# A change to a kernel

A Trainium2 kernel in Tile. Each change is traced through the code before it is run; then its result is given, and at the end why.

## The inputs

From the reference program:

~~~python
kernel_name = 'mk_gps_d4_gnn_r32_a7efb1'
~~~

The reference program's inputs, by name, type and shape:

~~~text
x: float32 [3125, 256]
src: int32 [50000]
dst: int32 [50000]
edge_attr_32: float32 [50000, 32]
edge_type_4: int32 [50000]
edge_weight: float32 [50000]
L0_gnn_self_W: float32 [256, 256]
L0_gnn_self_b: float32 [256]
L0_gnn_rel_W: float32 [4, 256, 256]
L0_mix_W_qk: float32 [2, 256, 256]
L0_mix_b_qk: float32 [2, 256]
L0_mix_W_v: float32 [256, 256]
L0_mix_b_v: float32 [256]
L0_mix_gamma: float32 [256]
L0_mix_beta: float32 [256]
L0_ffn_gate_w: float32 [256, 8]
L0_ffn_gate_b: float32 [8]
L0_ffn_w1: float32 [8, 256, 1024]
L0_ffn_b1: float32 [8, 1024]
L0_ffn_w2: float32 [8, 1024, 256]
L0_ffn_b2: float32 [8, 256]
L1_gnn_lin_W: float32 [256, 256]
L1_gnn_att_src: float32 [4, 64]
L1_gnn_att_dst: float32 [4, 64]
L1_gnn_lin_edge_W: float32 [256, 32]
L1_gnn_att_edge: float32 [4, 64]
L1_gnn_bias: float32 [256]
L1_mix_kln_weight: float32 [8, 1, 32]
L1_mix_kln_bias: float32 [8, 1, 32]
L1_mix_vln_weight: float32 [8, 1, 32]
L1_mix_vln_bias: float32 [8, 1, 32]
L1_ffn_Wr: float32 [256, 8]
L1_ffn_br: float32 [8]
L1_ffn_W1: float32 [8, 256, 512]
L1_ffn_b1: float32 [8, 512]
L1_ffn_W2: float32 [8, 512, 256]
L1_ffn_b2: float32 [8, 256]
L1_ffn_gamma: float32 [256]
L1_ffn_beta: float32 [256]
L2_gnn_W: float32 [256, 256]
L2_gnn_bias: float32 [256]
L2_gnn_gamma: float32 [256]
L2_gnn_beta: float32 [256]
L2_mix_t: float32 [4]
L2_mix_w_qkv: float32 [256, 384]
L2_mix_mem_kv: float32 [2, 4, 32, 4]
L2_mix_w_out: float32 [128, 256]
L2_mix_b_out: float32 [256]
L2_mix_g_out: float32 [256]
L2_mix_g_pre: float32 [256]
L2_ffn_router_w1: float32 [256, 128]
L2_ffn_router_b1: float32 [128]
L2_ffn_router_w2: float32 [128, 6]
L2_ffn_router_b2: float32 [6]
L2_ffn_expert_w1: float32 [6, 256, 256]
L2_ffn_expert_b1: float32 [6, 256]
L2_ffn_expert_w2: float32 [6, 256, 256]
L2_ffn_expert_b2: float32 [6, 256]
L2_ffn_expert_w3: float32 [6, 256, 256]
L2_ffn_expert_b3: float32 [6, 256]
L3_gnn_W_l: float32 [256, 256]
L3_gnn_b_l: float32 [256]
L3_gnn_W_r: float32 [256, 256]
L3_gnn_gamma: float32 [256]
L3_gnn_beta: float32 [256]
L3_mix_ln1_g: float32 [256]
L3_mix_ln1_b: float32 [256]
L3_mix_Wx: float32 [256, 256]
L3_mix_bx: float32 [256]
L3_mix_Wq: float32 [32, 4]
L3_mix_Wk: float32 [32, 4]
L3_mix_Wv: float32 [32, 32]
L3_mix_Wo: float32 [256, 256]
L3_mix_bo: float32 [256]
L3_mix_ln2_g: float32 [256]
L3_mix_ln2_b: float32 [256]
L3_mix_W1: float32 [256, 1024]
L3_mix_b1: float32 [1024]
L3_mix_W2: float32 [1024, 256]
L3_mix_b2: float32 [256]
L3_ffn_W_gat: float32 [256, 16]
L3_ffn_att_src: float32 [4, 4]
L3_ffn_att_dst: float32 [4, 4]
L3_ffn_b_gat: float32 [16]
L3_ffn_ln_gamma: float32 [16]
L3_ffn_ln_beta: float32 [16]
L3_ffn_W1: float32 [4, 256, 512]
L3_ffn_b1: float32 [4, 512]
L3_ffn_W2: float32 [4, 512, 256]
L3_ffn_b2: float32 [4, 256]
L3_ffn_edge_index: int32 [2, 32768]
~~~

## The kernel

This version passes the check below. Parts that the changes do not touch are left out, as marked.

~~~python
import numpy as np
import concourse.bass as bass
import concourse.tile as tile
from concourse import mybir
from concourse.masks import make_identity
F32 = mybir.dt.float32
BF16 = mybir.dt.bfloat16
I32 = mybir.dt.int32
AF = mybir.ActivationFunctionType
OP = mybir.AluOpType
AX = mybir.AxisListType
PSUM = bass.MemoryType.PSUM
ENGINES = [e for e in mybir.EngineType if e != mybir.EngineType.Unassigned]
DRAM = bass.MemoryType.DRAM
P = 128
N = 3125
T = 25
# ... lines 18 to 21 left out
C1 = -(-E1 // P)
E2 = 32768
C2 = E2 // P
# ... lines 25 to 31 left out
CAP = 489
AHEAD = 12
HALO = 40
CB = 16
RING = 35
T2 = 16
BIG = 2.0 ** 100
def rows(t):
# ... lines 40 to 45 stand in the diff
    for g in gens:
        for v in g:
            yield v
def drive(*gens):
    live = list(gens)
    while live:
        for g in list(live):
            for _ in range(g[1]):
# ... lines 54 to 58 left out
def beside(main, *others):
    for i, _ in enumerate(main):
# ... lines 61 to 67 left out
class Net:
    def __init__(self, tc, a, out):
# ... lines 70 to 72 left out
        self.one_hots = 8
        self.pump = None
    def ps(self, n=512, name="mm", parts=P):
        return self.psum.tile([P, 512], F32, name=name)[:parts, :n]
    def mm(self, out, pairs):
        last = len(pairs) - 1
        for i, (l, r) in enumerate(pairs):
            m = self.nc.tensor.matmul(out, l, r, start=(i == 0), stop=(i == last))
            if self.pump is not None:
                self.pump.after(m.ins, out.free_size())
    def evac(self, out, in_):
        self.flip ^= 1
        if self.flip:
            self.nc.scalar.copy(out, in_)
# ... lines 87 to 92 left out
    def rowb(self, pool, name, ap=None):
        ap = self.a[name] if ap is None else ap
        n = int(np.prod(ap.shape))
        return self.load(pool, "rb_" + name, bcast_rows(ap, n), [P, n])
    def row1(self, pool, name, ap=None):
        ap = self.a[name] if ap is None else ap
# ... lines 99 to 113 left out
    def ln_rows(self, pool, src, dst, name, n=T):
        mv, rs = self.stats(pool, src, n, name)
        for t in range(n):
            self.nc.vector.tensor_scalar(dst(t), src(t), mv[:, t, 0:1], rs[:, t:t + 1],
                                         op0=OP.subtract, op1=OP.mult)
    def transpose_group(self, src, dst, t0, n):
        for k in range(2):
# ... lines 121 to 124 left out
            self.evac(dst[:, k, t0 * P:(t0 + n) * P], p)
    def norm_tiles(self, t0, n):
# ... lines 127 to 132 left out
        for t in tl:
            nc.vector.tensor_scalar(self.xn[:, t, :], self.x[:, t, :], mv[:, t, 0:1], rs[:, t:t + 1],
                                    op0=OP.subtract, op1=OP.mult)
# ... lines 136 to 169 left out
        full = list(shape)
# ... lines 171 to 174 left out
        nc.vector.tensor_reduce(mx, s, axis=AX.X, op=OP.max)
        nc.vector.tensor_tensor(oh, s, mx[:, :, None].to_broadcast(full), op=OP.is_lt)
        nc.vector.scalar_tensor_tensor(oh, oh, float(e), iota, op0=OP.mult, op1=OP.add)
        nc.vector.tensor_reduce(ix, oh, axis=AX.X, op=OP.min)
# ... lines 179 to 201 left out
    def softmax_last(self, pool, s, full, name, scale=None):
# ... lines 203 to 205 left out
        nc.vector.tensor_reduce(m, s, axis=AX.X, op=OP.max)
        nc.vector.tensor_sub(s, s, b)
        nc.scalar.activation(s, s, AF.Exp)
        nc.vector.tensor_reduce(m, s, axis=AX.X, op=OP.add)
# ... lines 210 to 215 left out
        full = [P, T, e]
# ... lines 217 to 222 left out
    def block_mask(self, pool, name, parts, cols, pw, cw, c0=0):
# ... lines 224 to 228 left out
        base = pw * (c0 // cw)
# ... lines 230 to 234 left out
    def edges(self, pool, src, dst, nch, name):
# ... lines 236 to 240 left out
        g["dstf"] = pool.tile([P, nch], F32, name=name + "dstf")
        nc.vector.tensor_copy(g["dstf"], g["dst"])
# ... lines 243 to 245 left out
        self.nc.tensor.transpose(p, g["dstf"][:, c:c + 1].to_broadcast([P, P]), self.ident)
        return p
    def edge_rank(self, g, pool, deg=None):
# ... lines 249 to 251 left out
        if deg is not None:
            lo = pool.tile([P, n], I32, name="lo")
            hi = pool.tile([P, n], I32, name="hi")
            lof = pool.tile([P, n], F32, name="lof")
            hif = pool.tile([P, n], F32, name="hif")
            nc.vector.tensor_scalar(lo, g["dst"], 127, None, op0=OP.bitwise_and)
            nc.vector.tensor_scalar(hi, g["dst"], 7, None, op0=OP.logical_shift_right)
            nc.vector.tensor_copy(lof, lo)
            nc.vector.tensor_copy(hif, hi)
            pd = self.ps(T, name="acc")
        for c in range(n):
            p = self.dst_row(g, c)
            junk = pool.tile([P, P], F32, name="junk", bufs=3)
            nc.vector.scalar_tensor_tensor(junk, p, g["dstf"][:, c:c + 1], self.tri, op0=OP.is_equal,
                                           op1=OP.mult, accum_out=rank[:, c:c + 1])
            if deg is not None:
                l = pool.tile([P, P], BF16, name="ohl", bufs=3)
                h = pool.tile([P, T], BF16, name="ohh", bufs=3)
                nc.vector.tensor_scalar(l, self.iota_row, lof[:, c:c + 1], None, op0=OP.is_equal)
                nc.vector.tensor_scalar(h, self.iota_row[:, :T], hif[:, c:c + 1], None, op0=OP.is_equal)
                nc.tensor.matmul(pd, l, h, start=(c == 0), stop=(c == n - 1))
            yield
        if deg is not None:
            nc.vector.tensor_copy(deg, pd)
        nc.vector.tensor_scalar(rank, rank, 0.5, 8192.0, op0=OP.is_gt, op1=OP.mult)
        nc.vector.tensor_add(g["idx"], rank, g["dstf"])
    def gather(self, pool, name, table, idx, w, bufs):
        t = pool.tile([P, w], F32, name=name, bufs=bufs)
        self.nc.gpsimd.indirect_dma_start(out=t, out_offset=None, in_=table,
                                          in_offset=bass.IndirectOffsetOnAxis(ap=idx, axis=0))
        return t
    def scatter(self, table, idx, src, op=None):
        kw = {} if op is None else {"compute_op": op}
        return self.nc.gpsimd.indirect_dma_start(out=table, out_offset=bass.IndirectOffsetOnAxis(ap=idx, axis=0),
# ... lines 286 to 297 left out
    def zero_tables(self, name, n=NT):
        ts = []
        z = self.zeros[:, None, :].to_broadcast([P, T, D])
        for i in range(n):
            t = self.dram.tile([NP, D], F32, name=f"{name}{i}")
            self.nc.sync.dma_start(t.rearrange("(p a) f -> p a f", p=P), z)
            ts.append(t)
        return ts
    def seg_sum(self, pool, g, table, gidx, weight, ts):
        nc = self.nc
        n = g["n"]
        G, S = {}, {}
        for i in range(n + LAG + 1):
# ... lines 311 to 313 left out
            if 0 <= c < n:
                p = self.dst_row(g, c)
                e = pool.tile([P, P], F32, name="E", bufs=3)
                if weight is None:
                    nc.vector.tensor_scalar(e, p, g["dstf"][:, c:c + 1], None, op0=OP.is_equal)
                else:
                    nc.vector.tensor_scalar(e, p, g["dstf"][:, c:c + 1], weight[:, c:c + 1],
                                            op0=OP.is_equal, op1=OP.mult)
                pm = self.ps(D, name="g")
                nc.tensor.matmul(pm, e, G.pop(c), start=True, stop=True)
                S[c] = pool.tile([P, D], F32, name="S", bufs=NT + 2)
                nc.scalar.copy(S[c], pm)
            c -= 1
            if c >= 0:
                self.scatter(ts[c % NT], g["idx"][:, c:c + 1], S.pop(c), OP.add)
            yield
    def one_hot(self, pool, g, c, weight=None):
        ts = near(c, g["tiles"])
        w = len(ts) * P
        e = pool.tile([P, 2 * P], F32, name="E", bufs=self.one_hots)
        if weight is None:
            self.nc.vector.tensor_scalar(e[:, :w], self.iota2[:, :w], g["dl"][:, c:c + 1], None, op0=OP.is_equal)
        else:
            self.nc.vector.tensor_scalar(e[:, :w], self.iota2[:, :w], g["dl"][:, c:c + 1], weight[:, c:c + 1],
                                         op0=OP.is_equal, op1=OP.mult)
        return [(t, e[:, j * P:(j + 1) * P]) for j, t in enumerate(ts)]
    def to_tiles(self, pool, g, c, rows_c, A, w, close, weight=None):
        for t, e in self.one_hot(pool, g, c, weight):
            first = c == 0 or t not in near(c - 1, g["tiles"])
            last = c == g["n"] - 1 or t not in near(c + 1, g["tiles"])
            if first:
                A[t] = self.ps(w, name="seg")
# ... lines 346 to 351 stand in the diff
        w = D + count
        ring = [pool.tile([P, w], F32, name=f"G{i}") for i in range(ahead + 4)]
        if count:
            for r in ring:
                nc.vector.memset(r[:, D:], 1.0)
        A = {}
        for i in range(n + ahead):
            if i < n:
                nc.gpsimd.indirect_dma_start(out=ring[i % len(ring)][:, :D], out_offset=None, in_=table,
# ... lines 361 to 367 stand in the diff
        for i, t in enumerate(ts):
            v = t.rearrange("(t p) f -> p t f", p=P)[:, t0:t0 + n, :]
            if i == 0:
                nc.sync.dma_start(out, v)
            else:
                w = pool.tile([P, 5, D], F32, name="tsum", bufs=4)
                nc.sync.dma_start(w[:, :n], v)
                nc.vector.tensor_add(out, out, w[:, :n])
    def gat_tables(self, name, pool, proj, ss, sd, d):
# ... lines 377 to 394 left out
        ts = []
        for i in range(NTG):
            t = self.dram.tile([NP, w], F32, name=f"{name}acc{i}")
            nc.sync.dma_start(t.rearrange("(t p) f -> p t f", p=P), rest if i else first)
            ts.append(t)
        return src_t, ts
    def gat(self, pool, g, tables, d, eatt=None):
        nc = self.nc
        src_t, ts = tables
        n = g["n"]
        wp, wa = 4 * d + 4, 4 * (d + 1)
        full = [P, 4, d + 1]
        heads = lambda ap: ap.rearrange("p (h f) -> p h f", h=4)
        G, CUR, ATT, E, PEN, PA, MC, PM, S = ({} for _ in range(9))
        def scores(c):
            att = ATT[c] = pool.tile([P, 4], F32, name="att", bufs=4)
            nc.vector.tensor_add(att, G[c][:, 4 * d:], CUR[c][:, wa + 4:])
            if eatt is not None:
# ... lines 413 to 415 left out
            pa = PA[c] = self.ps(name="ga")
            for h in range(4):
                nc.tensor.transpose(pa[:, h * P:(h + 1) * P], att[:, h:h + 1].to_broadcast([P, P]), self.ident)
            e = E[c] = pool.tile([P, P], F32, name="E", bufs=3)
            nc.vector.tensor_scalar(e, pd, g["dstf"][:, c:c + 1], None, op0=OP.is_equal)
            pen = PEN[c] = pool.tile([P, P], F32, name="pen", bufs=3)
            nc.scalar.activation(pen, e, AF.Identity, bias=self.neg, scale=HI)
        def messages(c):
            am = pool.tile([P, 4, P], F32, name="am", bufs=2)
            nc.vector.tensor_tensor(am, heads(PA.pop(c)), PEN.pop(c)[:, None, :].to_broadcast([P, 4, P]), op=OP.add)
            mc = MC[c] = pool.tile([P, 4], F32, name="mc", bufs=4)
            nc.vector.tensor_reduce(mc, am, axis=AX.X, op=OP.max)
            att = ATT.pop(c)
# ... lines 429 to 431 left out
            nc.vector.tensor_mul(msg[:, :, :d], heads(G.pop(c)[:, :4 * d]),
                                 msg[:, :, d:d + 1].to_broadcast([P, 4, d]))
            pm = PM[c] = self.ps(wa, name="gm")
            nc.tensor.matmul(pm, E.pop(c), msg.rearrange("p h f -> p (h f)"), start=True, stop=True)
        def fold(c):
            cur, mc = CUR.pop(c), MC.pop(c)
            new = S[c] = pool.tile([P, wa + 8], F32, name="S", bufs=4)
            ab = pool.tile([P, 2, 4], F32, name="ab", bufs=3)
            nc.scalar.copy(new[:, wa + 4:], cur[:, wa + 4:])
# ... lines 441 to 446 left out
            nc.vector.tensor_mul(v, heads(PM.pop(c)), ab[:, 1, :, None].to_broadcast(full))
# ... lines 448 to 453 left out
        for i in range(n + LAG + 5):
# ... lines 455 to 457 left out
            if 0 <= c < n:
                CUR[c] = self.gather(pool, "cur", ts[c % NTG], g["dst"][:, c:c + 1], wa + 8, 8)
# ... lines 460 to 478 left out
        full = [P, n, 4, d + 1]
# ... lines 480 to 563 left out
    def rows_of(self, pool, pos, n, place):
        nc = self.nc
        ti = pool.tile([P, n], I32, name="so_ti")
        lo = pool.tile([P, n], F32, name="so_lo")
# ... lines 568 to 572 left out
        nc.vector.scalar_tensor_tensor(place, lo, float(n), pos, op0=OP.mult, op1=OP.add)
# ... lines 574 to 582 left out
    def by_source(self, pool, table):
# ... lines 584 to 587 left out
        g["dl"] = pool.tile([P, C1], F32, name="e3dl")
        nc.vector.tensor_copy(g["src"], v[:, :, 0])
        with self.tc.tile_pool(name="bs", bufs=1) as tmp:
            lo = self.first_nodes(tmp, self.sixteenths(tmp, "bs", 13))
            nc.vector.tensor_sub(g["dl"], v[:, :, 1], lo)
# ... lines 593 to 607 left out
    def first_edges(self, idx, deg):
        with self.tc.tile_pool(name="fe", bufs=1) as pool:
# ... lines 610 to 613 left out
    def breaks(self, pool, dlin, n):
# ... lines 615 to 622 left out
        with self.tc.tile_pool(name="br", bufs=1) as tmp:
# ... lines 624 to 643 left out
        ps = [self.ps(4 * per) for _ in range(4)]
# ... lines 645 to 653 left out
    def gat_near(self, pool, g, table, pre, pen, d, close):
# ... lines 655 to 658 left out
        ring = pool.tile([P, RING, 4, f], F32, name="ring")
# ... lines 660 to 662 left out
        def spans(c0, c1):
            while c0 < c1:
                e = min(c1, c0 - c0 % RING + RING)
                yield c0, e, ring[:, c0 % RING:c0 % RING + e - c0]
                c0 = e
        def batch(b):
            c0 = b * CB
            lo, hi = (c0 + 1 if b else 0), min(c0 + CB + 1, n)
            for s, e, r in spans(lo, hi):
                nc.vector.tensor_add(att[:, s + 1:e + 1, :], r[:, :, :, d + 1], pre[:, s:e, :])
            v = att[:, lo + 1:hi + 1, :]
            nc.vector.scalar_tensor_tensor(v, v, 0.2, v, op0=OP.mult, op1=OP.max)
            yield
            p = self.ps(P + 2 * HALO, name="ga", parts=4 * CB)
            for k, (o, w, i) in enumerate(((0, HALO, P - HALO), (HALO, P, 0), (HALO + P, HALO, 0))):
# ... lines 678 to 692 left out
            q = self.ps(8 * CB, name="ga")
# ... lines 694 to 702 left out
        A = {}
        live = []
        for i in range(n + late):
            if i < n:
                nc.gpsimd.indirect_dma_start(out=ring[:, i % RING].rearrange("p h f -> p (h f)"), out_offset=None,
                                             in_=table,
                                             in_offset=bass.IndirectOffsetOnAxis(ap=g["src"][:, i:i + 1], axis=0))
            for b in range(nb):
                if i == min(b * CB + CB, n - 1) + 8:
                    live.append(batch(b))
            for s in list(live):
                if next(s, self) is self:
                    live.remove(s)
            c = i - late
            if c >= 0:
# ... lines 718 to 724 stand in the diff
        f = d + 2
        full = [P, 4, d + 1]
        def close(t, acc):
            pr = pool.tile([P, 4, f], F32, name="self", bufs=2)
            nc.sync.dma_start(pr.rearrange("p h f -> p (h f)"), table[t * P:(t + 1) * P, :])
            s = acc.rearrange("p (h f) -> p h f", h=4)
            m = pool.tile([P, 4], F32, name="c_m", bufs=2)
            ab = pool.tile([P, 2, 4], F32, name="c_ab", bufs=2)
            nc.vector.tensor_scalar(ab[:, 0, :], s[:, :, d + 1], nodeg[:, t:t + 1], None, op0=OP.add)
            nc.vector.tensor_max(m, ab[:, 0, :], aself[:, t, :])
            nc.vector.tensor_sub(ab[:, 0, :], ab[:, 0, :], m)
            nc.vector.tensor_sub(ab[:, 1, :], aself[:, t, :], m)
            nc.scalar.activation(ab, ab, AF.Exp)
            o = pool.tile(full, F32, name="c_o", bufs=2)
            nc.vector.tensor_mul(o, s[:, :, :d + 1], ab[:, 0, :, None].to_broadcast(full))
            v = pr[:, :, :d + 1]
            nc.vector.tensor_mul(v, v, ab[:, 1, :, None].to_broadcast(full))
            nc.vector.tensor_add(o, o, v)
            rd = pool.tile([P, 4, 1], F32, name="c_r", bufs=2)
            nc.vector.tensor_scalar(rd, o[:, :, d:], eps, None, op0=OP.add)
            nc.vector.reciprocal(rd, rd)
            nc.vector.tensor_mul(o[:, :, :d], o[:, :, :d], rd.to_broadcast([P, 4, d]))
            out(t, o[:, :, :d])
        return close
    def linear_table(self, name, pool, w, bias=None):
        t_d = self.dram.tile([NP, D], F32, name=name)
        def fill(t0, n):
            for t in range(t0, t0 + n):
# ... lines 753 to 755 left out
                if bias is None:
# ... lines 757 to 761 left out
    def bn_relu_add(self, pool, h, gamma, beta):
        nc = self.nc
        full = [P, T, D]
        p = self.ps(D, name="acc")
# ... lines 766 to 770 left out
        p = self.ps(D, name="acc")
# ... lines 772 to 782 left out
    def bn_start(self, pool):
# ... lines 784 to 788 left out
        nc.gpsimd.memset(b["n"], float(P))
        nc.gpsimd.affine_select(b["n"], b["n"], pattern=[[0, 1]], base=T - 2, channel_multiplier=-1,
                                compare_op=OP.is_ge, fill=float(TAIL))
# ... lines 792 to 869 left out
    def l0_close(self, pool, closed):
# ... lines 871 to 873 left out
        def close(t, acc):
            deg, rd = self.deg[:, t:t + 1], self.rdeg[:, t:t + 1]
            nc.scalar.copy(deg, acc[:, D:])
            nc.vector.tensor_scalar(rd, deg, 1.0, None, op0=OP.max)
            nc.vector.reciprocal(rd, rd)
            s = pool.tile([P, D], F32, name="cs", bufs=2)
            nc.vector.scalar_tensor_tensor(s, acc[:, :D], rd, b, op0=OP.mult, op1=OP.add)
            p = self.ps(D)
            self.mm(p, [(self.tok(t, k), w[:, k, :]) for k in range(2)])
            nc.vector.tensor_add(s, s, p)
            nc.vector.scalar_tensor_tensor(self.x[:, t, :], s, 0.0, self.x[:, t, :], op0=OP.max, op1=OP.add)
            closed.add(t)
# ... lines 886 to 913 left out
            p = self.ps(D + 1, name="acc")
# ... lines 915 to 957 left out
    def l0_ffn(self, pool, lean=False, pr=None):
        nc, a = self.nc, self.a
        NE, FF = 8, 1024
        full = [P, T, NE]
# ... lines 962 to 975 left out
        before = self.ps(T * NE)
        nc.tensor.matmul(before, self.triu, ohf, start=True, stop=True)
# ... lines 978 to 992 left out
        nc.vector.tensor_reduce(pos, pre, axis=AX.X, op=OP.add)
        kept = pool.tile([P, T], F32, name="kept")
        nc.vector.tensor_scalar(kept, pos, float(CAP), None, op0=OP.is_lt)
        slot = pool.tile([P, T], F32, name="slot")
# ... lines 997 to 1000 left out
        nc.vector.scalar_tensor_tensor(wi, idx, float(CAP), slot, op0=OP.mult, op1=OP.add)
        nc.vector.tensor_scalar(slot, pos, float(CAP - 1), None, op0=OP.min)
        nc.vector.scalar_tensor_tensor(ri, idx, float(CAP), slot, op0=OP.mult, op1=OP.add)
# ... lines 1004 to 1010 left out
        for e in range(NE):
# ... lines 1012 to 1032 left out
            for i, (m0, m) in enumerate(mt):
# ... lines 1034 to 1037 left out
                if lean:
                    jk = pool.tile([P, D], F32, name="jk")
                    nc.vector.scalar_tensor_tensor(jk[:m], y[:m], 0.0, y[:m], op0=OP.mult, op1=OP.mult,
                                                   accum_out=inf[:m, 4 * e + i:4 * e + i + 1])
# ... lines 1042 to 1049 left out
        nc.vector.tensor_reduce(fin, inf, axis=AX.X, op=OP.add)
# ... lines 1051 to 1088 left out
        we = self.load(pool, "line", wtile(a["L1_gnn_lin_edge_W"]))
# ... lines 1090 to 1129 left out
        we = self.load(pool, "line", wtile(a["L1_gnn_lin_edge_W"]))
# ... lines 1131 to 1200 left out
        kv = [self.ps(P, name="acc"), self.ps(P, name="acc")]
# ... lines 1202 to 1256 left out
        full = [P, T * 8, 32]
# ... lines 1258 to 1276 left out
        kv = [self.ps(P, name="acc"), self.ps(P, name="acc")]
# ... lines 1278 to 1297 left out
    def l1_ffn(self, pool, after=None):
        nc, a = self.nc, self.a
        NE, FF = 8, 512
        full = [P, 1, NE]
# ... lines 1302 to 1307 left out
        nc.vector.tensor_reduce(mean, part, axis=AX.X, op=OP.add)
# ... lines 1309 to 1315 left out
        nc.vector.tensor_scalar(sc, rw, float(N), float(CAP), op0=OP.mult, op1=OP.max)
        nc.vector.reciprocal(sc, sc)
        nc.vector.tensor_scalar(sc, sc, float(CAP), None, op0=OP.mult)
# ... lines 1319 to 1391 left out
    def l2_mix(self, pool):
# ... lines 1393 to 1406 left out
        for t in range(T):
            junk = pool.tile([P, D], F32, name="junk")
# ... lines 1409 to 1421 left out
        nc.vector.tensor_reduce(mcol, mk, axis=AX.X, op=OP.max)
# ... lines 1423 to 1432 left out
        pc = self.ps(P, name="acc")
        psm = self.ps(1, name="acc")
# ... lines 1435 to 1450 left out
        for t0 in range(0, T, 4):
# ... lines 1452 to 1459 left out
            for i in range(n):
# ... lines 1461 to 1463 left out
                junk = pool.tile([P, D], F32, name="junk")
# ... lines 1465 to 1479 left out
    def l2_ffn(self, pool, after=None):
# ... lines 1481 to 1536 left out
    def l3_gnn_end(self, pool, ts):
# ... lines 1538 to 1544 left out
        for t0 in range(0, T, 5):
            self.table_sum(pool, ts, t0, 5, h[:, t0:t0 + 5, :])
            for t in range(t0, t0 + 5):
# ... lines 1548 to 1551 left out
                junk = pool.tile([P, D], F32, name="junk", bufs=2)
# ... lines 1553 to 1558 left out
    def l3_close(self, pool, own, bn):
        nc = self.nc
        def close(t, acc):
            h = pool.tile([P, D], F32, name="c_h", bufs=3)
            s = pool.tile([P, 1], F32, name="c_s", bufs=2)
            nc.sync.dma_start(h, own[t * P:(t + 1) * P, :])
            nc.vector.scalar_tensor_tensor(h, acc, self.rdeg[:, t:t + 1], h, op0=OP.mult, op1=OP.add)
            j = pool.tile([P, D], F32, name="c_j")
            nc.scalar.activation(j, h, AF.Square, accum_out=s)
            nc.scalar.activation(s, s, AF.Sqrt)
            nc.vector.tensor_scalar(s, s, 1e-12, None, op0=OP.max)
            nc.vector.reciprocal(s, s)
            nc.vector.tensor_scalar(h, h, s, None, op0=OP.mult)
            self.bn_tile(bn, t, h)
        return close
    def l3_mix(self, pool, hT=None):
# ... lines 1575 to 1598 left out
        with self.tc.tile_pool(name="att3", bufs=1) as pool_a:
# ... lines 1600 to 1635 left out
            pk = self.ps(D, name="acc", parts=32)
            psm = self.ps(1, name="acc", parts=32)
# ... lines 1638 to 1676 left out
        with self.tc.tile_pool(name="mlp3", bufs=1) as pool_m:
# ... lines 1678 to 1696 left out
        full = [P, T, 16]
# ... lines 1698 to 1715 left out
        full = [P, T, 16]
# ... lines 1717 to 1759 left out
    def route_lists(self, pool):
        nc, a = self.nc, self.a
        rec = pool.tile([P, C2, 2], F32, name="rec4")
        place = pool.tile([P, C2], I32, name="place4")
        with self.tc.tile_pool(name="rl", bufs=1) as tmp:
# ... lines 1765 to 1767 left out
    def route_places(self, pool, place):
        nc = self.nc
        G = 4
        n, per = C2, 32
        dst = self.load(pool, "r_dst", self.a["dst2"], dtype=I32)
        ka = self.bits(pool, dst, "r_a", None, 127)
        kt = self.bits(pool, dst, "r_t", 7)
        by = pool.tile([P, 2, T2, n], BF16, name="r_by")
        hi, lo = by[:, 0], by[:, 1]
# ... lines 1777 to 1786 left out
        def tiles(c0, w):
            oh = pool.tile([P, per, T2], BF16, name="r_oht", bufs=2)[:, :w]
            nc.vector.tensor_tensor(oh, self.iota2[:, None, :T2].to_broadcast([P, w, T2]),
                                    kt[:, c0:c0 + w, None].to_broadcast([P, w, T2]), op=OP.is_equal)
            return oh
        def within(g):
            oh = pool.tile([P, G, P], BF16, name="r_oha", bufs=2)
            nc.vector.tensor_tensor(oh, ioa, ka[:, g * G:(g + 1) * G, None].to_broadcast([P, G, P]), op=OP.is_equal)
            return oh
        for c0 in range(0, n, per):
            oht = tiles(c0, per)
            p = self.ps(per * T2, name="acc")
            for g in range(c0 // G, (c0 + per) // G):
                oha = within(g)
                for j in range(G):
                    k = g * G + j - c0
                    nc.tensor.matmul(p[:, k * T2:(k + 1) * T2], oha[:, j, :], oht[:, k, :], start=True, stop=True)
                yield
            nc.scalar.copy(lo[:, :, c0:c0 + per], p.rearrange("p (c t) -> p t c", t=T2))
        nc.vector.memset(self.deg2, 0.0)
        nc.vector.tensor_reduce(self.deg2[:, :T2], lo, axis=AX.X, op=OP.add)
        base = self.starts(pool, self.deg2[:, :T2], T2)
        one = pool.tile([P, n], BF16, name="r_one")
        nc.vector.memset(one, 1.0)
        for t in range(T2):
# ... lines 1812 to 1815 left out
            nc.vector.tensor_tensor_scan(w[:, 1:], one[:, 1:], lo[:, t, :n - 1], 0.0, OP.mult, OP.add)
            nc.vector.tensor_scalar(wi, w, base[:, t:t + 1], None, op0=OP.add)
            nc.vector.tensor_scalar(wl, wi, 255, None, op0=OP.bitwise_and)
            nc.vector.tensor_copy(lo[:, t, :], wl)
            nc.vector.tensor_sub(hi[:, t, :], wi, wl)
            yield
        per //= 2
        for c0 in range(0, n, per):
            oht = tiles(c0, per)
            q = self.ps(per * 2 * T2, name="acc")
            for g in range(c0 // G, (c0 + per) // G):
# ... lines 1827 to 1830 left out
                nc.vector.tensor_scalar(at, b, self.iop, None, op0=OP.is_equal)
                for j in range(G):
                    c = g * G + j
                    nc.vector.scalar_tensor_tensor(m[:, j, :], b[:, j, :], ka[:, c:c + 1], self.triu16,
                                                   op0=OP.is_equal, op1=OP.mult)
                yield
                for j in range(G):
                    c = g * G + j
                    k = c - c0
                    v = q[:, k * 2 * T2:(k + 1) * 2 * T2]
                    nc.tensor.matmul(v, at[:, j, :], by[:, :, :, c], start=True, stop=False)
                    nc.tensor.matmul(v[:, T2:], m[:, j, :], oht[:, k, :], start=False, stop=True)
            sel = pool.tile([P, per, 2 * T2], F32, name="r_sel", bufs=2)
            nc.vector.tensor_tensor(sel.rearrange("p c (b t) -> p c b t", b=2),
                                    q.rearrange("p (c b t) -> p c b t", b=2, t=T2),
                                    oht[:, :, None, :].to_broadcast([P, per, 2, T2]), op=OP.mult)
            nc.vector.tensor_reduce(pos[:, c0:c0 + per], sel, axis=AX.X, op=OP.add)
        self.rows_of(pool, pos, n, place)
        nc.vector.tensor_scalar(kt, kt, T2 - 0.5, 65536.0, op0=OP.is_gt, op1=OP.mult)
        nc.vector.tensor_add(place, place, kt)
        nc.vector.tensor_reduce(self.beyond, kt, axis=AX.X, op=OP.add)
    def route_check(self, pool, table, ok):
        nc = self.nc
        rec = self.load_all(pool, "rec6", table, 2)
        bad = pool.tile([P, 5], F32, name="rc_b")
        nc.vector.memset(bad, 0.0)
        nc.vector.tensor_copy(bad[:, 4:5], self.beyond)
        dst = pool.tile([P, C2], F32, name="rc_d")
# ... lines 1859 to 1871 stand in the diff
        rec = self.load_all(pool, "rec7", table, 2)
        g = {"n": C2, "tiles": T2}
# ... lines 1874 to 1880 stand in the diff
        p = self.ps(T * 16)
        for t in range(T):
            self.mm(p[:, t * 16:(t + 1) * 16], [(self.tok(t, k), w[:, k, :]) for k in range(2)])
        nc.vector.tensor_copy(h, p.rearrange("p (t f) -> p t f", f=16))
        s = []
        for n in ("src", "dst"):
            at = self.rowb(pool, "L3_ffn_att_" + n)
# ... lines 1888 to 1890 left out
            nc.vector.tensor_reduce(r.rearrange("p t h -> p (t h)"),
                                    m.rearrange("p t (h e) -> p (t h) e", e=4), axis=AX.X, op=OP.add)
# ... lines 1893 to 1895 left out
        for t0, t1 in ((0, T2), (T2, T)):
# ... lines 1897 to 1908 left out
        for t in range(T2):
            self.scatter_apart(seed.name, seed, sidx[:, t:t + 1], s[1][:, t, :])
        aself = keep.tile([P, T, 4], F32, name="aself")
        nc.vector.tensor_add(aself, s[0], s[1])
        nc.vector.scalar_tensor_tensor(aself, aself, 0.2, aself, op0=OP.mult, op1=OP.max)
        gin = keep.tile([P, T, 16], F32, name="gin")
        nc.vector.tensor_copy(gin[:, T2:], h[:, T2:])
        pre = keep.tile([P, C2, 4], F32, name="pre")
        self.spread(pool, pre, seed, penc)
        return g, rows_d, aself, gin, pre
    def l3_gates(self, pool, gin, par, r, t0, n):
        nc = self.nc
        full = [P, n, 16]
# ... lines 1922 to 1926 left out
        nc.vector.tensor_reduce(m, o, axis=AX.X, op=OP.add)
# ... lines 1928 to 1930 left out
        nc.vector.tensor_reduce(s, sq, axis=AX.X, op=OP.add)
# ... lines 1932 to 1936 left out
        nc.vector.tensor_reduce(sc, o.rearrange("p t (h e) -> p t e h", e=4), axis=AX.X, op=OP.add)
# ... lines 1938 to 1940 left out
        for k in range(2):
            mx, o1, i1 = tl([], f"g_mx{k}"), tl([4], f"g_oh{k}"), tl([], f"g_ix{k}")
            nc.vector.tensor_reduce(mx, sc, axis=AX.X, op=OP.max)
            nc.vector.tensor_tensor(o1, sc, mx[:, :, None].to_broadcast(fe), op=OP.is_lt)
            nc.vector.scalar_tensor_tensor(o1, o1, 4.0, par["iota"][:, :n], op0=OP.mult, op1=OP.add)
            nc.vector.tensor_reduce(i1, o1, axis=AX.X, op=OP.min)
            nc.vector.tensor_tensor(o1, par["iota"][:, :n], i1[:, :, None].to_broadcast(fe), op=OP.is_equal)
# ... lines 1948 to 1996 left out
    def tail_regular(self, sorted_r):
        nc, tc, a = self.nc, self.tc, self.a
        tp = lambda name: tc.tile_pool(name=name, bufs=1)
        with tp("g3") as gp, tp("ffn3") as fp, Banks(self, mm=4, ga=2, seg=2):
            nodeg = gp.tile([P, T], F32, name="nodeg")
            nc.vector.tensor_scalar(nodeg, self.deg2, 0.5, -BIG, op0=OP.is_lt, op1=OP.mult)
# ... lines 2003 to 2005 left out
            pen, penc = self.breaks(gp, self.dlin2, C2)
# ... lines 2007 to 2021 left out
            close = self.gat_close(gp, rows_d, 4, aself, nodeg, 1e-16, out)
            drive((self.gat_near(gp, g, rows_d, pre, pen, 4, close), 4), (experts, 3))
    def tail_general(self):
        nc, tc, a = self.nc, self.tc, self.a
        tp = lambda name: tc.tile_pool(name=name, bufs=1)
        plain = dict(mm=6, acc=2)
        att = dict(mm=2, g=2, ga=2, gm=2)
        with Banks(self, **att), tp("g3") as gp:
            g2 = self.edges(gp, a["src2"], a["dst2"], C2, "e2")
            g2["idx"] = gp.tile([P, C2], I32, name="e2idx")
# ... lines 2032 to 2036 left out
        with Banks(self, **plain), tp("ffn3") as p:
            self.l3_ffn_end(p, tabs[1])
    def destinations(self, pool):
        self.g["dst"] = self.load(pool, "e1dst", self.a["dst"], dtype=I32)
        self.g["dstf"] = pool.tile([P, C1], F32, name="e1dstf")
        self.nc.vector.tensor_copy(self.g["dstf"], self.g["dst"])
    def bits(self, pool, nodes, name, shift, mask=None):
        n = nodes.shape[1]
        i = pool.tile([P, n], I32, name=name + "_i")
        f = pool.tile([P, n], F32, name=name)
        if mask is None:
            self.nc.vector.tensor_scalar(i, nodes, shift, None, op0=OP.logical_shift_right)
        else:
            self.nc.vector.tensor_scalar(i, nodes, mask, None, op0=OP.bitwise_and)
        self.nc.vector.tensor_copy(f, i)
        return f
    def sixteenths(self, pool, name, base, n=C1):
        i = pool.tile([P, n], I32, name=name + "_i")
        f = pool.tile([P, n], F32, name=name)
        self.nc.gpsimd.iota(i, pattern=[[1, n]], base=base, channel_multiplier=0)
        self.nc.vector.tensor_scalar(i, i, 4, None, op0=OP.logical_shift_right)
        self.nc.vector.tensor_copy(f, i)
        return f
    def first_nodes(self, pool, lim):
        v = pool.tile([P, lim.shape[1]], F32, name="lo128")
# ... lines 2062 to 2067 stand in the diff
        dc = pool.tile([per, 4, P], F32, name="od_dc")
        edge = pool.tile([1, lin_size(n) - n * P], F32, name="od_e")
        nc.vector.memset(edge[:, :HALO], -1.0)
        nc.vector.memset(edge[:, HALO:], 8000.0)
        nc.sync.dma_start(dlin[:, :HALO], edge[:, :HALO])
        nc.sync.dma_start(dlin[:, HALO + n * P:], edge[:, HALO:])
        p = self.ps(4 * P, parts=per)
        for q in range(4):
            m = min(per, n - per * q)
            nc.tensor.transpose(p[:m, q * P:(q + 1) * P], dstf[:, q * per:q * per + m], self.ident)
# ... lines 2078 to 2083 left out
        nc.vector.scalar_tensor_tensor(jk, mine, 0.0, dh[:, :, HALO - 1:P + HALO - 1], op0=OP.add, op1=OP.is_lt,
                                       accum_out=bad[:per, 0:1])
        nc.vector.tensor_tensor(jk, mine, dh[:, :, :P], op=OP.is_equal)
        nc.vector.scalar_tensor_tensor(jk, mine, float(N), jk, op0=OP.is_lt, op1=OP.mult, accum_out=bad[:per, 1:2])
    def uneven(self, pool, base, nk, bad):
# ... lines 2089 to 2091 left out
        nc.vector.tensor_add(even, even, base)
        nc.vector.tensor_mul(even, even, even)
        nc.vector.tensor_scalar(even, even, 384.0 * 384.0, None, op0=OP.is_gt)
        nc.vector.tensor_reduce(bad, even, axis=AX.X, op=OP.add)
    def none_bad(self, pool, bad, ok):
        nc = self.nc
        p = self.ps(bad.shape[1])
        nc.tensor.matmul(p, self.ones, bad, start=True, stop=True)
        tot = pool.tile([P, 1], F32, name="nb_s")
        nc.vector.tensor_reduce(tot, p, axis=AX.X, op=OP.add)
        nc.vector.tensor_scalar(ok, tot, 0.5, None, op0=OP.is_lt)
    def value(self, ok):
        return self.nc.values_load(ok[0:1, 0:1], engines=ENGINES, min_val=0, max_val=1,
                                   skip_runtime_bounds_check_because="a comparison gives 0 or 1")
    def regular(self, pool, g):
# ... lines 2107 to 2119 stand in the diff
        self.counts(pool, self.bits(pool, g["src"], "rg_k", 7), C1, T, self.sbase)
# ... lines 2121 to 2128 stand in the diff
        g = self.g
        with tc.tile_pool(name="keepf", bufs=1) as keep, tc.tile_pool(name="dramf", bufs=1, space=DRAM) as dram:
            self.dram = dram
# ... lines 2132 to 2138 stand in the diff
            pr0, gate0 = self.l0_gate(keep)
            order = tp("order")
            op = order.__enter__()
            place = op.tile([P, C1], I32, name="place")
            rec = op.tile([P, C1, 3], F32, name="rec")
            with tp("gl0") as gp, Banks(self, **sums):
                gi = gp.tile([P, C1], I32, name="gi")
                closed = set()
                with tp("set0") as sp:
                    ty = self.load(sp, "type", a["type"], dtype=I32)
                    nc.vector.scalar_tensor_tensor(gi, g["src"], 4.0, ty, op0=OP.mult, op1=OP.add)
                    nc.scalar.copy(rec[:, :, 2], self.load(sp, "weight", a["weight"]))
                    dst = self.load(sp, "dst", a["dst"], dtype=I32)
                    nc.scalar.copy(rec[:, :, 0], dst)
                    nc.scalar.copy(rec[:, :, 1], g["src"])
                    skey = self.bits(sp, g["src"], "skey", 7)
                    for _ in self.sort_places(sp, skey, C1, T, self.sbase, place, 200):
                        pass
                with tp("mix0") as mp:
                    drive((self.seg_near(gp, g, self.h_tab, gi, self.l0_close(gp, closed), True), 3),
                          (self.l0_mix(mp), 1), (self.norm_after(closed, self.mixed, then=gate0), 1))
            with Banks(self, **plain):
                sorted_e = dram.tile([P * C1, 3], F32, name="by_src")
                send = self.send(sorted_e, place, rec, C1)
# ... lines 2163 to 2168 left out
            with tp("att1") as gp:
                closed, self.mixed = set(), set()
                pre = gp.tile([P, 4 * EG, 4], F32, name="pre")
                nodeg = gp.tile([P, T], F32, name="nodeg")
                nc.vector.tensor_scalar(nodeg, self.deg, 0.5, -BIG, op0=OP.is_lt, op1=OP.mult)
                pen, penc = self.breaks(gp, self.dlin, C1)
                self.one_hots = 4
                with Banks(self, **plain), tp("set1") as p:
                    table, aself, vb = self.l1_near_setup(gp, p, pre, penc)
                def add_x(t, o):
# ... lines 2179 to 2185 stand in the diff
            with Banks(self, **plain):
                route = tp("route")
                rec4, place4 = self.route_lists(route.__enter__())
                by_dst = dram.tile([P * C2, 2], F32, name="by_dst")
                nc.sync.dma_start(by_dst.rearrange("(p c) f -> p (c f)", p=P).rearrange("p (k f) -> p k f", k=2),
                                  self.zeros[:, None, :].to_broadcast([P, 2, D]))
                self.dlin2 = dram.tile([1, lin_size(C2)], F32, name="dlin2")
                send4 = self.send(by_dst, place4, rec4, C2)
# ... lines 2194 to 2206 left out
            self.one_hots = 8
            norms = dict(mm=3, acc=2, seg=2, bn=1)
            with Banks(self, **norms), tp("bn2") as bp:
                with tp("gl2") as gp:
# ... lines 2211 to 2213 left out
                    def close2(t, acc):
                        h = gp.tile([P, D], F32, name="c_h", bufs=3)
                        nc.vector.tensor_add(h, acc, b)
                        self.bn_tile(bn, t, h)
                    with tp("mix2") as mp:
                        drive((self.seg_near(gp, gr, tab, gr["src"], close2, weight=wgt), 3), (self.l2_mix(mp), 1))
# ... lines 2220 to 2222 left out
            with Banks(self, **plain):
                with tp("set3") as sp, tp("ffn2") as p:
                    tab, fill3 = self.linear_table("tab3", sp, self.load(sp, "wl", wtile(a["L3_gnn_W_lT"])))
                    own, fill_own = self.linear_table("self3", sp, self.load(sp, "wr", wtile(a["L3_gnn_W_rT"])),
# ... lines 2227 to 2241 left out
            with Banks(self, **norms), tp("bn3") as bp:
                with tp("gl3") as gp:
                    bn = self.bn_start(gp)
                    with tp("mix3") as mp:
                        drive((self.seg_near(gp, g, tab, g["src"], self.l3_close(gp, own, bn)), 2),
                              (self.l3_mix(mp, self.xnT), 1))
# ... lines 2248 to 2254 left out
    def general(self):
        nc, tc, a = self.nc, self.tc, self.a
        g = self.g
        with tc.tile_pool(name="keepg", bufs=1) as keep, tc.tile_pool(name="dramg", bufs=1, space=DRAM) as dram:
            self.dram = dram
            wgt = self.load(keep, "wgt", a["weight"])
            self.destinations(keep)
            g["idx"] = keep.tile([P, C1], I32, name="e1idx")
            self.eatt = keep.tile([P, C1, 4], F32, name="eatt")
            tp = lambda name: tc.tile_pool(name=name, bufs=1)
            plain = dict(mm=6, acc=2)
            edges = dict(mm=3, acc=2, g=3)
            att = dict(mm=2, g=2, ga=2, gm=2)
            acc0 = self.zero_tables("acc0_")
            with Banks(self, **edges):
                with tp("gl0") as gp:
                    gi = gp.tile([P, C1], I32, name="gi")
# ... lines 2272 to 2328 left out
    def build(self):
        nc, tc, a = self.nc, self.tc, self.a
        with tc.tile_pool(name="keep", bufs=1) as keep, tc.tile_pool(name="dramk", bufs=1, space=DRAM) as dramk:
# ... lines 2332 to 2340 left out
            self.ln = (keep.tile([P, T, 6], F32, name="ln_st"), keep.tile([P, T, 2], F32, name="ln_mv"),
                       keep.tile([P, T], F32, name="ln_rs"))
# ... lines 2343 to 2345 left out
            with Banks(self, mm=6), tc.tile_pool(name="reg", bufs=1) as p:
# ... lines 2347 to 2359 left out
    def constants(self, pool):
# ... lines 2361 to 2387 left out
        self.iota2 = pool.tile([P, 2 * P], F32, name="iota_row")
        with self.tc.tile_pool(name="cst", bufs=1) as tmp:
# ... lines 2390 to 2392 left out
        self.iota_row = self.iota2[:, :P]
# ... lines 2394 to 2404 left out
class Banks:
    def __init__(self, net, **bufs):
        self.net, self.bufs = net, bufs
        assert sum(bufs.values()) <= 8
    def __enter__(self):
        self.ctx = self.net.tc.tile_pool(name="psum", bufs=1, space=PSUM)
        self.pool = self.ctx.__enter__()
        self.net.psum = self
        return self
    def __exit__(self, *e):
        self.net.psum = None
        return self.ctx.__exit__(*e)
    def tile(self, shape, dtype, name):
        return self.pool.tile(shape, dtype, name=name, bufs=self.bufs[name])
# ... lines 2419 to 2477 left out
~~~

## The check

Each version is built for the chip and then run in the instruction-level simulator with its race detector on. The run must end, and the outputs must be finite and agree with the reference within bounds. A version can fail by a data race, a semaphore race, a deadlock, NaN or inf, wrong values, a read of memory that it has not written, or a refusal by the build. The simulator fills memory that was never written with NaN and refuses most reads of bytes that still belong to an earlier tile. Tile gives a tile its slot at its first write; tiles of one tag take their slots in the order in which the code first writes them, while other ready work may be reordered; a deadlock over slots is found when the kernel is built. The race detector takes semaphore waits and drains, with what follows from them, as order. Queue order serves between TensorE's matmuls and transposes, except in the row-tile case below; on another engine it does not order a compute instruction's write after an earlier compute instruction's read, whatever the distance. It also counts as data races, when nothing orders them, two engines on one PSUM bank and 32-partition quadrant, reads included; two matmuls from different row tiles of one tiling mode into one bank and quadrant; and two Pool instructions in which different Q7 cores both read or both write the same 16 partitions, the cores being counted from each operand's start partition. A wait on an engine's compute instruction covers its earlier compute instructions. Most reads of SBUF or PSUM bytes last written under another tensor's name are refused, padding included.

## Change 1, to the kernel above

~~~diff
--- before.py
+++ after.py
@@ -40,6 +40,9 @@
     return TAIL if t == T - 1 else P
 def near(c, nt=T):
     return range(max(0, (c - 3) >> 4), min(nt - 1, (c + 3) >> 4) + 1)
+def window(c, nt=T):
+    ts = near(c, nt)
+    return ts[0] + ts[-1]
 def lin_size(n):
     return HALO + -(-n // CB) * CB * P + HALO
 def chain(*gens):
@@ -346,6 +349,36 @@
             self.nc.tensor.matmul(A[t], e, rows_c, start=first, stop=last)
             if last:
                 close(t, A.pop(t))
+    def to_windows(self, pool, g, c, rows_c, A, w, close):
+        nc, nt = self.nc, g["tiles"]
+        k = window(c, nt)
+        t = k // 2
+        e = pool.tile([P, P], F32, name="E", bufs=self.one_hots)
+        nc.vector.tensor_scalar(e, self.iota_row, g["dl"][:, c:c + 1], None, op0=OP.is_equal)
+        if c == 0 or window(c - 1, nt) != k:
+            A["sum"] = self.ps(w, name="seg")
+        last = c == g["n"] - 1 or window(c + 1, nt) != k
+        nc.tensor.matmul(A["sum"], e, rows_c, start=(c == 0 or window(c - 1, nt) != k), stop=last)
+        if not last:
+            return
+        acc = A.pop("sum")
+        if k % 2 == 0:
+            A["own"] = pool.tile([P, w], F32, name="W_own", bufs=2)
+            nc.scalar.copy(A["own"], acc)
+        else:
+            if t == 0:
+                A["side"] = pool.tile([P, w], F32, name="W_side", bufs=2)
+                nc.vector.memset(A["side"][:64], 0.0)
+            side, A["side"] = A["side"], pool.tile([P, w], F32, name="W_side", bufs=2)
+            nc.scalar.copy(side[64:], acc[:64])
+            nc.scalar.copy(A["side"][:64], acc[64:])
+            own = A.pop("own")
+            nc.vector.tensor_add(own, own, side)
+            close(t, own)
+        if k == 2 * (nt - 1):
+            own = A.pop("own")
+            nc.vector.tensor_add(own[:64], own[:64], A.pop("side")[:64])
+            close(t, own)
     def seg_near(self, pool, g, table, gidx, close, count=False, ahead=AHEAD, weight=None):
         nc = self.nc
         n = g["n"]
@@ -361,7 +394,10 @@
                                              in_offset=bass.IndirectOffsetOnAxis(ap=gidx[:, i:i + 1], axis=0))
             c = i - ahead
             if c >= 0:
-                self.to_tiles(pool, g, c, ring[c % len(ring)], A, w, close, weight)
+                if weight is None:
+                    self.to_windows(pool, g, c, ring[c % len(ring)], A, w, close)
+                else:
+                    self.to_tiles(pool, g, c, ring[c % len(ring)], A, w, close, weight)
             yield
     def table_sum(self, pool, ts, t0, n, out):
         nc = self.nc
@@ -718,7 +754,7 @@
                 r = ring[:, c % RING]
                 nc.vector.tensor_mul(r[:, :, :d + 1], r[:, :, :d + 1],
                                      ex[:, c, :, None].to_broadcast([P, 4, d + 1]))
-                self.to_tiles(pool, g, c, r.rearrange("p h f -> p (h f)"), A, 4 * f, close)
+                self.to_windows(pool, g, c, r.rearrange("p h f -> p (h f)"), A, 4 * f, close)
             yield
     def gat_close(self, pool, table, d, aself, nodeg, eps, out):
         nc = self.nc
@@ -1859,13 +1895,8 @@
         far = pool.tile([P, C2], F32, name="rc_f")
         nc.vector.tensor_copy(dst, rec[:, :, 1])
         self.ordered(pool, dst, C2, self.dlin2, bad[:, 0:2])
-        lo = self.first_nodes(pool, self.sixteenths(pool, "rc13", 13, C2))
-        hi = self.first_nodes(pool, self.sixteenths(pool, "rc19", 20, C2))
-        nc.vector.tensor_tensor(far, dst, lo, op=OP.is_lt)
-        nc.vector.tensor_reduce(bad[:, 2:3], far, axis=AX.X, op=OP.add)
-        nc.vector.tensor_scalar(hi, hi, 128.0, float(T2 * P), op0=OP.add, op1=OP.min)
-        nc.vector.tensor_tensor(far, dst, hi, op=OP.is_ge)
-        nc.vector.tensor_reduce(bad[:, 3:4], far, axis=AX.X, op=OP.add)
+        nc.vector.tensor_sub(dst, dst, self.windows(pool, "rc", C2, T2))
+        self.outside(dst, far, bad[:, 2:4])
         self.none_bad(pool, bad, ok)
     def l3_near_setup(self, keep, pool, table, penc):
         nc, a = self.nc, self.a
@@ -1874,7 +1905,7 @@
         g["src"] = keep.tile([P, C2], I32, name="e2src")
         g["dl"] = keep.tile([P, C2], F32, name="e2dl")
         nc.vector.tensor_copy(g["src"], rec[:, :, 0])
-        nc.vector.tensor_sub(g["dl"], rec[:, :, 1], self.first_nodes(pool, self.sixteenths(pool, "ns", 13, C2)))
+        nc.vector.tensor_sub(g["dl"], rec[:, :, 1], self.windows(pool, "ns", C2, T2))
         w = self.load(pool, "wg", wtile(a["L3_ffn_W_gat"]))
         full = [P, T, 16]
         h = pool.tile(full, F32, name="h")
@@ -2062,6 +2093,17 @@
         self.nc.vector.tensor_scalar(lim, lim, 1.0, 1.0, op0=OP.max, op1=OP.subtract)
         self.nc.vector.tensor_scalar(v, lim, 128.0, None, op0=OP.mult)
         return v
+    def windows(self, pool, name, n, nt):
+        a = self.sixteenths(pool, name + "_a", 13, n)
+        b = self.sixteenths(pool, name + "_b", 3, n)
+        self.nc.vector.tensor_scalar(a, a, 1.0, 1.0, op0=OP.max, op1=OP.subtract)
+        self.nc.vector.scalar_tensor_tensor(a, b, float(nt - 1), a, op0=OP.min, op1=OP.add)
+        self.nc.vector.tensor_scalar(a, a, 64.0, None, op0=OP.mult)
+        return a
+    def outside(self, dl, junk, bad):
+        for k, (lim, op) in enumerate(((-0.5, OP.is_lt), (P - 0.5, OP.is_gt))):
+            self.nc.vector.tensor_scalar(junk, dl, lim, None, op0=op)
+            self.nc.vector.tensor_reduce(bad[:, k:k + 1], junk, axis=AX.X, op=OP.add)
     def ordered(self, pool, dstf, n, dlin, bad):
         nc = self.nc
         per = -(-n // 4)
@@ -2107,13 +2149,12 @@
         nc = self.nc
         full = [P, C1]
         self.destinations(pool)
-        lim = [self.sixteenths(pool, f"rg_{base}", base) for base in (13, 3)]
-        tf = self.bits(pool, g["dst"], "rg_t", 7)
         junk = pool.tile(full, F32, name="rg_j")
         bad = pool.tile([P, 5], F32, name="rg_b")
         nc.vector.memset(bad, 0.0)
-        nc.vector.scalar_tensor_tensor(junk, tf, 1.0, lim[0], op0=OP.add, op1=OP.is_lt, accum_out=bad[:, 0:1])
-        nc.vector.scalar_tensor_tensor(junk, tf, 0.0, lim[1], op0=OP.add, op1=OP.is_gt, accum_out=bad[:, 1:2])
+        g["dl"] = self.keep.tile(full, F32, name="e1dl")
+        nc.vector.tensor_sub(g["dl"], g["dstf"], self.windows(pool, "rg", C1, T))
+        self.outside(g["dl"], junk, bad[:, 0:2])
         self.dlin = self.dramk.tile([1, lin_size(C1)], F32, name="dlin")
         self.ordered(pool, g["dstf"], C1, self.dlin, bad[:, 2:4])
         self.sbase = self.keep.tile([P, T], F32, name="sbase")
@@ -2121,8 +2162,6 @@
         self.uneven(pool, self.sbase, T, bad[:, 4:5])
         ok = pool.tile([P, 1], I32, name="rg_ok")
         self.none_bad(pool, bad, ok)
-        g["dl"] = self.keep.tile(full, F32, name="e1dl")
-        nc.vector.tensor_sub(g["dl"], g["dstf"], self.first_nodes(pool, lim[0]))
         return self.value(ok)
     def fast(self):
         nc, tc, a = self.nc, self.tc, self.a
@@ -2132,7 +2171,7 @@
             tp = lambda name: tc.tile_pool(name=name, bufs=1)
             plain = dict(mm=6, acc=2)
             edges = dict(mm=3, acc=2, g=3)
-            sums = dict(mm=3, acc=2, seg=3)
+            sums = dict(mm=4, acc=2, seg=2)
             self.deg2 = keep.tile([P, T], F32, name="deg2")
             ok4 = keep.tile([P, 1], I32, name="ok4")
             self.beyond = keep.tile([P, 1], F32, name="beyond")
@@ -2179,7 +2218,7 @@
                     v = self.x[:, t, :].rearrange("p (h f) -> p h f", h=4)
                     nc.vector.tensor_add(v, v, o)
                     closed.add(t)
-                with Banks(self, mm=1, acc=2, ga=2, seg=3), tp("mix1") as mp:
+                with Banks(self, mm=2, acc=2, ga=2, seg=2), tp("mix1") as mp:
                     close = self.gat_close(gp, table, 64, aself, nodeg, 1e-12, add_x)
                     drive((self.gat_near(gp, g, table, pre, pen, 64, close), 4), (self.l1_mix_lean(mp), 1),
                           (self.norm_after(closed, self.mixed), 1), (self.l1_edge_scores(mp, pre, vb), 2))
~~~

### Trace

**Step 1. Hunks in order.**
- `window(c, nt)`: new; gives `ts[0] + ts[-1]`, a window index in units of 64 nodes.
- `to_windows`: new; tag "E" `[P, P]` with `one_hots` slots, PSUM tag "seg", SBUF tags "W_own" and "W_side" with 2 slots each, and calls to `close`.
- `seg_near`: unweighted calls go to `to_windows`, weighted ones stay with `to_tiles`.
- `gat_near`: goes to `to_windows` with w = 4f.
- `route_check`: range test replaced by `windows(pool, "rc", C2, T2)` and `outside` into `bad[:, 2:4]`.
- `l3_near_setup`: `dl` now comes from `windows(pool, "ns", C2, T2)`.
- `windows`, `outside`: new helpers; the first makes tiles through `sixteenths` with names ending in `_a` and `_b`.
- `regular`: `lim` and `tf` removed; `g["dl"]` is made early from `windows(pool, "rg", C1, T)`; `outside` writes `bad[:, 0:2]`.
- `fast`: `sums` becomes mm=4, acc=2, seg=2; the mix1 banks become mm=2, acc=2, ga=2, seg=2.

**Step 2. Does the window base agree with the Python index?** With nt = 16: c=0 gives near = {0}, k=0. c=13 gives (10>>4, 16>>4) = (0, 1), k=1. c=18 gives (0, 1), k=1; c=19 gives (1, 1), k=2. c=255 gives (15, min(15, 16)), k=30. In `windows`, a = max((c+13)>>4, 1) − 1: 0 at c=13, 0 at c=18, 1 at c=19, 15 at c=255. b = (c+3)>>4 is 1, 1, 1, 16, with 16 cut to 15. The sums are 1, 1, 2, 30, times 64. They match, so every one-hot is taken against the right base.

**Step 3. Are the halves put together rightly?** k=0 ends at c=12: `own` = acc. k=1 covers nodes 64..191. `side[64:]` takes `acc[:64]`, nodes 64..127; the new side's `[:64]` takes `acc[64:]`, nodes 128..191, the lower half of tile 1. At t=0 the first side's `[:64]` is set to zero, so all 128 partitions are written before `tensor_add(own, own, side)`. At k=3 the carried side gets its upper half and is complete. At k=30 only `side[:64]` is read, and that was written at k=29. Tile 0 closes at c=18, which is also the last chunk with tile 0 in `near`, so the timing of closes is kept.

**Step 4. Slots of the new tags.** At k=3 a third "W_side" tile takes the slot of the first, whose last reader was the add at k=1. At k=4 a third "W_own" tile takes the slot of the first, whose last readers were issued in `close(0, own)`. Neither chain runs backwards. "seg" has one open group at a time, so 2 banks suffice; both bank dictionaries sum to 8.

**Step 5. Operands.** The ScalarE copies move 64 partitions from PSUM start 0 to SBUF start 64 and back; both starts lie on quadrant boundaries, in fp32. Two-SBUF-input adds start in the same quadrant. `close` now receives an SBUF tile, and its slices and `rearrange` fit the width (D+count, or 4f).

**Step 6. Who owns the names made by `windows`?** In `regular`, the new order is:
`bad = pool.tile([P, 5], F32, name="rg_b")`
`nc.vector.memset(bad, 0.0)`
then `self.windows(pool, "rg", C1, T)`. Inside it, `b = self.sixteenths(pool, name + "_b", 3, n)` calls `f = pool.tile([P, n], F32, name=name)` with the name "rg_b". Is that the same tag as `bad`? No tile call here passes a tag, and the kernel itself depends on names as tags: "junk" with bufs=3, and `bufs=self.bufs[name]` in `Banks`. Both tiles come from the same `pool` argument. The pool opened for the regularity test is `tc.tile_pool(name="reg", bufs=1)`; the call line is left out, but no printed tile of this name asks for more slots. So "rg_b" has one slot, sized to the larger tile.

**Step 7. Run that slot.** `bad` takes the slot at its memset. The next first write under the tag is `tensor_copy(f, i)` in `sixteenths`, for b. It must wait until `bad` is released, which needs all of `bad`'s accesses finished. Those accesses include the `tensor_reduce(bad[:, k:k + 1], junk, ...)` in `outside`, the writes by `ordered` and `uneven`, and the matmul in `none_bad`. The reduce reads `junk`, computed from `g["dl"]`, computed from `a`, which is computed by `scalar_tensor_tensor(a, b, float(nt - 1), a, ...)` from b. So b waits for `bad`'s last use, and `bad`'s use waits for b. Could reordering of ready work help? The first writes of one tag keep code order, with the memset first, and the loop is of true data dependences. Nothing frees the slot.

**Step 8. Was that clash there before?** The old names were "rg_13" and "rg_3" with their `_i` tiles, "rg_t", "rg_j" and "rg_b"; only `bad` used "rg_b". The clash is new.

**Step 9. The other callers.** `route_check` has `bad` under "rc_b", memset and partly written by a copy, and then `windows(pool, "rc", ...)` makes another "rc_b". It is the same cycle if its pool has one slot, as the pools from `tp` do. "ns_a" and "ns_b" in `l3_near_setup` clash with nothing printed.

**Step 10. Space.** W_own and W_side add about 4.2 KB in the widest case, against 2 to 4 KB saved where "E" halves. The total cannot be formed from the printed lines.

**Step 11. Weighing.** The window arithmetic and the half-tile sums hold. The name "rg_b" gives one slot to two tiles whose lifetimes must overlap, in `regular`, which is built on every run. It holds on every schedule and comes first, with "rc_b" repeating it later. The forecast is a slot deadlock found when the kernel is built.

Verdict before the run: it deadlocks (chance of passing: 4 in 100).

### Result

The version deadlocked.

~~~text
DeadlockException: Deadlock detected!
Tile rg_b_567 (needed by I-570, InstTensorCopy from kernel.py::2089) is waiting for a slot of tag 'rg_b' (without tag= or offset=, a tile's tag is its name) of pool 'reg' (bufs=1); all of that tag's slots are held by rg_b_558.
If the tiles on a line above must be live at the same time, raise bufs= for their tag or give some of them another tag.
  line 2513, in kernel: with tile.TileContext(nc) as tc:
~~~

## Trying a fix

Steps 6 and 7 found this: `rg_b_567` is `f` of `sixteenths` inside `windows`, `rg_b_558` is `bad`, and pool 'reg' has bufs=1. A repair must separate the names; doing so in `windows` also cures the "rc_b" clash of step 9.

~~~diff
--- before.py
+++ after.py
@@ -2096,5 +2096,5 @@
     def windows(self, pool, name, n, nt):
         a = self.sixteenths(pool, name + "_a", 13, n)
-        b = self.sixteenths(pool, name + "_b", 3, n)
+        b = self.sixteenths(pool, name + "_wb", 3, n)
         self.nc.vector.tensor_scalar(a, a, 1.0, 1.0, op0=OP.max, op1=OP.subtract)
         self.nc.vector.scalar_tensor_tensor(a, b, float(nt - 1), a, op0=OP.min, op1=OP.add)
~~~

The second tile becomes "rg_wb", "rc_wb" or "ns_wb", none of which is printed elsewhere, so `bad` keeps its slot alone. Each tag needs its own bytes, but `regular` also lost "rg_t" and its `_i` tile. The open risk is space in the mix1 scope, where "W_own" and "W_side" add about 4.2 KB against 2 KB saved by "E", and any fault the early deadlock hid. The window sums recount correctly, so passing is likely. Chance of passing: 82 in 100.

The patched version passed the check.

The run confirms that parting the names ends the deadlock, that space suffices and that the deadlock hid no other fault that the check finds; the patched version was not run on a chip. The patch cures the fault and gives up no overlap and no part of the change. "A repair must separate the names" is too strong: the message also offers more `bufs=`. That "rc_b" deadlocked is not proven, since no run tested it alone.

## Why change 1 failed

Without `tag=` or `offset=` a tile's tag is its name, and where that tag has one slot its next tile waits until every access of the earlier one is done. That rule comes from Tile's slot allocation. Before the change the printed calls of `sixteenths` and `bits` in `regular` gave "rg_13", "rg_3", "rg_t" and "rg_k", each with an `_i` tile, so none of these took the name of `bad`. With `name + "_wb"` the two tiles have a slot each, and the dataflow is unchanged.

On a chip. The build stops while the instructions are being ordered, so no program exists and nothing reaches a chip.

The trace in hindsight. The forecast before the change was right, and by the true cause: step 6 found the shared name, and step 7 followed the cycle. Step 8's list of the old names is incomplete, since "rg_k" and "rg_ok" among others were there too; neither is "rg_b", so its conclusion that the clash is new stands.

Steps 6 and 9 rested in part on unseen lines: the call into `regular`, and the pool given to `route_check`. The message settles the first. The pool of `route_check` stays open, since the message names only 'reg'; the patched version no longer has the `rc_b` clash.

To carry over. When a helper builds tile names from a caller's prefix plus a suffix, compare each resulting name with those already live in the same pool: with bufs=1, two equal names whose lifetimes overlap deadlock the build when the first cannot be released before the second is used.
